# A change to a kernel

A Trainium2 kernel in Tile. Each change is traced through the code before it is run; then its result is given, and at the end why.

## The reference

~~~python
import numpy as np
import jax
import jax.numpy as jnp
def _softmax(x, axis=-1):
    return jax.nn.softmax(x, axis=axis)
def _gelu(x):
    return jax.nn.gelu(x, approximate=True)
def _silu(x):
    return jax.nn.silu(x)
def _sigmoid(x):
    return jax.nn.sigmoid(x)
def _layernorm(x, axis=-1, eps=1e-05):
    m = jnp.mean(x, axis=axis, keepdims=True)
    v = jnp.var(x, axis=axis, keepdims=True)
    return (x - m) / jnp.sqrt(v + eps)
def _scatter_add(tgt, idx, src, axis=0):
    return tgt.at[idx].add(src)
def _segment_sum(src, seg, n):
    return jax.ops.segment_sum(src, seg, n)
kernel_name = 'mk_gnn_preln_d1_gnn_r8_ca77dd'
def setup_inputs(seed: int=0):
    np.random.seed(seed)
    _w = jnp.asarray
    def _rec_inputs():
        import jax
        import jax.numpy as jnp
        _gk = jax.random.key(seed)
        x = -0.000202 + 1 * jax.random.normal(jax.random.fold_in(_gk, 1), (6250, 128), jnp.float32)
        src = jax.random.randint(jax.random.fold_in(_gk, 2), (200000,), 0, 6250, jnp.int32)
        dst = jnp.minimum((6250 * jax.random.uniform(jax.random.fold_in(_gk, 3), (200000,)) ** 2.0).astype(jnp.int32), 49999)
        _o = jnp.argsort(dst, stable=True)
        src = src[_o]
        dst = dst[_o]
        edge_attr_20 = jax.random.uniform(jax.random.fold_in(_gk, 11), (200000, 20), jnp.float32, 0.0, 1)
        edge_weight1 = jax.random.uniform(jax.random.fold_in(_gk, 13), (200000, 1), jnp.float32, 0.0, 1)
        return (x, src, dst, edge_attr_20, edge_weight1)
    x, src, dst, edge_attr_20, edge_weight1 = _rec_inputs()
    def _L0_gnn_setup():
        import jax, jax.numpy as jnp
        import numpy as np
        N_ATOMS = 6250
        N_PAIRS = 200000
        F = 128
        NF = 128
        RBF = 20
        LOG2 = float(np.log(2.0))
        def shifted_softplus(x):
            return jax.nn.softplus(x) - LOG2
        key = jax.random.key(seed)
        ks = jax.random.split(key, 12)
        inv = lambda n: 1.0 / np.sqrt(n)
        return {'atomic_embedding': jax.random.normal(ks[0], (N_ATOMS, F), jnp.float32), 'pair_indices': jax.random.randint(ks[1], (2, N_PAIRS), 0, N_ATOMS, jnp.int32), 'f_ij': jax.random.uniform(ks[2], (N_PAIRS, RBF), jnp.float32), 'f_ij_cutoff': jax.random.uniform(ks[3], (N_PAIRS, 1), jnp.float32), 'W_in': jax.random.normal(ks[4], (F, NF), jnp.float32) * inv(F), 'W_f1': jax.random.normal(ks[5], (RBF, NF), jnp.float32) * inv(RBF), 'b_f1': jnp.zeros((NF,), jnp.float32), 'W_f2': jax.random.normal(ks[6], (NF, NF), jnp.float32) * inv(NF), 'b_f2': jnp.zeros((NF,), jnp.float32), 'W_o1': jax.random.normal(ks[7], (NF, F), jnp.float32) * inv(NF), 'b_o1': jnp.zeros((F,), jnp.float32), 'W_o2': jax.random.normal(ks[8], (F, F), jnp.float32) * inv(F), 'b_o2': jnp.zeros((F,), jnp.float32)}
    _L0_gnn_all = _L0_gnn_setup()
    _L0_gnn_in = {k: v for k, v in _L0_gnn_all.items() if k in ('W_in', 'W_f1', 'b_f1', 'W_f2', 'b_f2', 'W_o1', 'b_o1', 'W_o2', 'b_o2')}
    del _L0_gnn_all
    return {'x': x, 'src': src, 'dst': dst, 'edge_attr_20': edge_attr_20, 'edge_weight1': edge_weight1, 'L0_gnn_W_in': _L0_gnn_in['W_in'], 'L0_gnn_W_f1': _L0_gnn_in['W_f1'], 'L0_gnn_b_f1': _L0_gnn_in['b_f1'], 'L0_gnn_W_f2': _L0_gnn_in['W_f2'], 'L0_gnn_b_f2': _L0_gnn_in['b_f2'], 'L0_gnn_W_o1': _L0_gnn_in['W_o1'], 'L0_gnn_b_o1': _L0_gnn_in['b_o1'], 'L0_gnn_W_o2': _L0_gnn_in['W_o2'], 'L0_gnn_b_o2': _L0_gnn_in['b_o2']}
def reference(x, src, dst, edge_attr_20, edge_weight1, L0_gnn_W_in, L0_gnn_W_f1, L0_gnn_b_f1, L0_gnn_W_f2, L0_gnn_b_f2, L0_gnn_W_o1, L0_gnn_b_o1, L0_gnn_W_o2, L0_gnn_b_o2):
    import jax
    import jax.numpy as jnp
    def _L0_gnn_ref(atomic_embedding, pair_indices, f_ij, f_ij_cutoff, W_in, W_f1, b_f1, W_f2, b_f2, W_o1, b_o1, W_o2, b_o2):
        import jax, jax.numpy as jnp
        import numpy as np
        N_ATOMS = 6250
        N_PAIRS = 200000
        F = 128
        NF = 128
        RBF = 20
        LOG2 = float(np.log(2.0))
        def shifted_softplus(x):
            return jax.nn.softplus(x) - LOG2
        idx_i = pair_indices[0]
        idx_j = pair_indices[1]
        x = atomic_embedding @ W_in
        W_ij = shifted_softplus(f_ij @ W_f1 + b_f1) @ W_f2 + b_f2
        W_ij = W_ij * f_ij_cutoff
        x_ij = x[idx_j] * W_ij
        out = jax.ops.segment_sum(x_ij, idx_i, num_segments=N_ATOMS)
        return shifted_softplus(out @ W_o1 + b_o1) @ W_o2 + b_o2
    edge_index = jnp.stack([src, dst])
    h = jnp.maximum(_layernorm(x, axis=-1), 0.0)
    x = x + _L0_gnn_ref(h, edge_index, edge_attr_20, edge_weight1, L0_gnn_W_in, L0_gnn_W_f1, L0_gnn_b_f1, L0_gnn_W_f2, L0_gnn_b_f2, L0_gnn_W_o1, L0_gnn_b_o1, L0_gnn_W_o2, L0_gnn_b_o2)
    return x
_drawn_inputs = setup_inputs
def setup_inputs(seed=0):
    import zlib
    import numpy as np
    out = dict(_drawn_inputs(seed))
    spreads = {'L0_gnn_b_f1': (0.0, 0.1),
     'L0_gnn_b_f2': (0.0, 0.1),
     'L0_gnn_b_o1': (0.0, 0.1),
     'L0_gnn_b_o2': (0.0, 0.1)}
    factors = {}
    for name, (base, spread) in spreads.items():
        noise = np.random.default_rng([zlib.crc32(name.encode()), seed]).standard_normal(out[name].shape)
        drawn = base * np.exp(spread * noise) if base else spread * noise
        out[name] = jnp.asarray(drawn.astype(out[name].dtype))
    for name, factor in factors.items():
        out[name] = (out[name] * factor).astype(out[name].dtype)
    return out
~~~

## The kernel

This version passes the check below. Parts that the changes do not touch are left out, as marked.

~~~python
from contextlib import ExitStack
import concourse.bass as bass
import concourse.tile as tile
from concourse import mybir
from concourse._compat import with_exitstack
F32 = mybir.dt.float32
BF16 = mybir.dt.bfloat16
I32 = mybir.dt.int32
I16 = mybir.dt.int16
F16 = mybir.dt.float16
AF = mybir.ActivationFunctionType
ALU = mybir.AluOpType
AX = mybir.AxisListType
PSUM = bass.MemoryType.PSUM
DRAM = bass.MemoryType.DRAM
SP = mybir.EngineType.SP
EPS = 1e-5
P = 128
SC = 1024
SEG = 512
GRP = 16
# ... lines 22 to 34 stand in the diff
LCAP = 7
PW = 387
MW = 388
PREP_GAP = 9
TAIL_AHEAD = 5
WIN = 21
WSEG = 256
HB = 64
NR = 3 * WIN
NACC = 4
FPARTS = ((0, 3), (3, 2), (5, 1))
CQ = 16
EARLY_N = 256
ZMAX = 60.0
@with_exitstack
def tile_gnn(ctx: ExitStack, tc: tile.TileContext, x, fB, cT, srcT, srcr, dstr, win_, wf1, wf2, bias, bo1c, wo1,
             wo2, consts, ident, cmap, out, n_edges):
    nc = tc.nc
    N = out.shape[0]
    NP = x.shape[0]
    NB, RB, BE = fB.shape
    EP = NB * BE
    KF = 6 * RB
    K1 = KF + 3
    FE = RB * BE // P
    NSC = EP // SC
    HALF = NSC // 2
    spread = big(NSC)
    NCH = -(-n_edges // P)
    NQ = -(-NCH // 4)
    NPT = NP // P
    groups = node_groups(NP)
    tgroups = [(g * 512, min(4, (NP - g * 512) // P)) for g in range(-(-NP // 512))]
    NG = len(groups)
    caps = base_caps(NP, NSC)
    ACC_R = NP + P
    GN = NP // GRP
# ... lines 72 to 78 stand in the diff
    splain = [q for q in range(NQ) if q not in mpi]
    plain = {q: n for n, q in enumerate(splain)}
    NS = len(splain)
    LB, LE = listed(NS) if spread else (0, 0)
    CE = min(128, EP // P) if spread else EP // P
    CB = min(4 * NS + 64, EP // P) if spread else 0
    lend = splain[LE - 1] if LE else 0
    scat = [0] * (NQ + 60)
    for q in splain:
        scat[q + (2 if LB <= plain[q] < LE else 4)] += min(4, NCH - 4 * q)
    NW = (LE - LB) // SW
    LR = P * NW
    wend = [splain[LB + SW * (w + 1) - 1] for w in range(NW)]
    for w in range(NW):
        scat[wend[w] + 16] += 1
    for q in mpq[1::2] + mpq[-1:] * (len(mpq) % 2):
        scat[q + 10] += 1
    RET = max(120, sum(scat) - 64)
    ret_at = min(i for i in range(len(scat)) if sum(scat[:i + 1]) >= RET)
    cp = ctx.enter_context(tc.tile_pool(name="cp", bufs=1))
    dp = ctx.enter_context(tc.tile_pool(name="dp", bufs=1, space=DRAM))
    edge = ctx.enter_context(ExitStack())
    ld = edge.enter_context(tc.tile_pool(name="ld", bufs=3))
    wk = edge.enter_context(tc.tile_pool(name="wk", bufs=2))
    sp_ = edge.enter_context(tc.tile_pool(name="sp", bufs=4))
    ps = edge.enter_context(tc.tile_pool(name="ps", bufs=2, space=PSUM))
    accs = []
    for k in range(NACC):
        a_ = dp.tile([ACC_R + LR, P], F32, name=f"acc{k}")
        accs.append(a_)
    tab = dp.tile([NP * 3, P], BF16, name="tab")
    reld = dp.tile([NSC, SC], BF16, name="reld")
# ... lines 111 to 126 left out
    bo1_sb = cp.tile([P, 1], F32, name="bo1_sb")
    nbo1 = cp.tile([P, 1], F32, name="nbo1")
    srcT_sb = cp.tile([P, EP // P], I16, name="srcT_sb")
    wo1_sb = cp.tile([P, P], F32, name="wo1_sb")
    wo2_sb = cp.tile([P, P], F32, name="wo2_sb")
    accT = cp.tile([P, NP], F32, name="accT")
    zero = accT[:, :ACC_R // ZR]
    wgtb = cp.tile([P, 1], BF16, name="wgtb")
    iotw = cp.tile([P, GN // 2 + SLOTS], F16, name="iot")
    iot = iotw[:, GN // 2:]
    tri = cp.tile([P, P], BF16, name="tri")
    onesb = cp.tile([P, P], BF16, name="onesb")
    onesf = cp.tile([P, P], F32, name="onesf")
    thr = cp.tile([P, GRP - 1], F32, name="thr")
    ge = cp.tile([P, 4 * RKQ, GRP + 1], BF16, name="ge")
    dropT = cp.tile([P, EP // P], BF16, name="dropT")
    mos = []
    for i in range(2):
        mo_ = cp.tile([P, PW + 1], BF16, name=f"mo{i}")
        mos.append(mo_)
    rowid = con[:, 0:1]
    wgt = con[:, 1:2]
    wgt2 = con[:, 2:3]
    trash = con[:, 3:4]
    half = con[:, 4:5]
    lane = con[:, 13:14]
    off = con[:, 14:15]
    def zero_piece(eng, k, j, parts=1):
        v = accs[k][:ACC_R].rearrange("(p t) f -> p (t f)", p=P).rearrange("p (r e) -> r p e", r=ZR)
        w = ACC_R // ZR // parts
        for h in range(parts):
            eng.dma_start(v[j][:, h * w:(h + 1) * w], zero[:, :w])
    def zero_list(k, j):
        v = accs[k][ACC_R:].rearrange("(p t) f -> p (t f)", p=P)
        w = LR // ZL
        nc.sync.dma_start(v[:, j * w:(j + 1) * w], zero[:, :w])
    def rows(t, o, T):
        n = min(T, 2)
        return t[o:o + T * P, :].rearrange("(h p t) f -> p h (t f)", p=P, t=n)
    def wide(t, T):
        return t.rearrange("p (h t) f -> p h (t f)", t=min(T, 2))
    def nodes(t, o, T):
        return t[:, o:o + T * P].rearrange("f (h p t) -> f h t p", p=P, t=min(T, 2))
    def tiles(t, T):
        return t[:, :T].rearrange("f (h t) p -> f h t p", t=min(T, 2))
    def xt_load(g):
        o, T = groups[g]
        nc.sync.dma_start(wide(x_sb[:, o // P:o // P + T], T), rows(x, o, T))
    pst = {}
    def prep_stat(g):
        o, T = groups[g]
        bn = wk.tile([P, 4, 6], F32, tag="bn", name="bn", bufs=1)
        mv = wk.tile([P, 4, 2], F32, tag="mv", name="mv", bufs=1)
        for t in range(T):
            nc.vector.bn_stats(bn[:, t], x_sb[:, o // P + t])
        for t in range(T):
            nc.vector.bn_aggr(mv[:, t], bn[:, t])
        var = wk.tile([P, 4], F32, tag="var", name="var", bufs=1)
        nc.vector.tensor_scalar(var[:, :T], mv[:, :T, 1], EPS, None, op0=ALU.add)
        pst[g] = {"mv": mv, "var": var}
    def prep_rs0(g):
        T = groups[g][1]
        r0 = wk.tile([P, 4], F32, tag="r0", name="r0", bufs=1)
        nc.scalar.activation(r0[:, :T], pst[g]["var"][:, :T], AF.Ln)
        nc.scalar.activation(r0[:, :T], r0[:, :T], AF.Exp, scale=-0.5)
        pst[g]["r0"] = r0
    def prep_norm(g):
        o, T = groups[g]
        rs = wk.tile([P, 4], F32, tag="rs", name="rs", bufs=1)
        r0 = pst[g]["r0"]
# ... lines 197 to 220 left out
            nc.tensor.matmul(xps[:, t, :], pst[g]["h"][:, t, :], win_sb, start=True, stop=True)
        pst[g]["xs"] = xps
    def prep_x1(g):
        T = groups[g][1]
        x3 = wk.tile([P, 2, 3, P], BF16, tag="x3", name="x3", bufs=1)
        nc.scalar.copy(x3[:, :T, 0], pst[g]["xs"][:, :T])
        pst[g]["x3"] = x3
    def prep_rm(g):
        T = groups[g][1]
        rm = wk.tile([P, 2, P], F32, tag="rm", name="rm", bufs=1)
        nc.vector.tensor_tensor(rm[:, :T], pst[g]["xs"][:, :T], pst[g]["x3"][:, :T, 0], op=ALU.subtract)
        pst[g]["rm"] = rm
    def prep_x2(g):
        T = groups[g][1]
        nc.scalar.copy(pst[g]["x3"][:, :T, 1], pst[g]["rm"][:, :T])
    def prep_x3(g):
        o, T = groups[g]
        w = T * P
        x3 = pst[g]["x3"]
        nc.vector.tensor_tensor(x3[:, :T, 2], pst[g]["rm"][:, :T], x3[:, :T, 1], op=ALU.subtract)
        tab_write(g)
    def tab_write(g):
        o, T = groups[g]
        nc.sync.dma_start(tab[o * 3:(o + T * P) * 3, :].rearrange("(p t k) f -> p t k f", t=T, k=3),
                          pst[g]["x3"][:, :T])
        del pst[g]
    def fb_load(b):
        t_ = ld.tile([P, FE], F32, tag="fb", name="fb", bufs=2)
        nc.sync.dma_start(t_, fB[b].rearrange("r e -> (r e)").rearrange("(p e) -> p e", p=P))
        fst[b] = {"f": t_}
    def fb_1(b):
# ... lines 252 to 260 stand in the diff
    def fb_3(b):
        nc.scalar.copy(fst[b]["f3"][:, 1], fst[b]["fr"])
    def fb_4(b):
        f3 = fst[b]["f3"]
        nc.vector.tensor_tensor(f3[:, 2], fst[b]["fr"], f3[:, 1], op=ALU.subtract)
        nc.sync.dma_start(fsd[b].rearrange("g (p e) -> p g e", p=P), f3)
        del fst[b]
    def load_sc(s):
        n = min(SC, NQ * SEG - s * SC)
        pp, hh, nh = s % HALF, s // HALF, n // SEG
        top = caps[s]
        ft = fts[s % len(fts)]
        b, o = s * SC // BE, s * SC % BE
        for g, m in FPARTS:
            nc.sync.dma_start(ft[g * RB:(g + m) * RB, :n],
                              fsd[b, :m].rearrange("g (r e) -> (g r) e", r=RB)[:, o:o + n])
        rb = ld.tile([P, SEG], BF16, tag="rb", name="rb")
        for j in range(nh):
            nc.sync.dma_start(rb[j * HB:(j + 1) * HB], reld[s:s + 1, j * SEG:(j + 1) * SEG].to_broadcast([HB, SEG]))
        wn = ld.tile([P, 2, P], BF16, tag="wn", name="wn")
        _, regs = nc.values_load_multi_w_load_instructions(
            base_i[pp:pp + 1, hh, 0:2 * nh], engines=[SP], min_val=0, max_val=top,
            skip_runtime_bounds_check_because="clamped on the chip to [0, top]")
        for k in range(2 * nh):
            j, c = divmod(k, 2)
            nc.sync.dma_start(wn[j * HB:j * HB + NR, c, :], tab[bass.ds(regs[k] * 3, NR), :])
        loads[s] = (ft, rb, wn)
    def s1_pe(q):
        ft = loads[q // 2][0]
        j = q % 2
        z = ps.tile([P, 512], F32, tag="A", name="z", bufs=4)
        nc.tensor.matmul(z, ws, ft[:K1, j * SEG:(j + 1) * SEG], start=True, stop=True)
# ... lines 293 to 297 left out
    def s1_ln(q):
        a = st[q]["a"]
        nc.scalar.activation(a, a, AF.Ln, bias=half, scale=0.5)
# ... lines 301 to 309 left out
    def sb_load(k):
        qs = splain[2 * k:2 * k + 2]
        t_ = ld.tile([P, 2 * SEG], I16, tag="sb", name="sb", bufs=4)
        for j, q in enumerate(qs):
# ... lines 314 to 316 left out
            o = q % 2 * SEG
            nc.sync.dma_start(t_[:, j * SEG:(j + n) * SEG],
                              src16[q // 2:q // 2 + 1, o:o + n * SEG].to_broadcast([P, n * SEG]))
        sbs[k] = t_
    def plainq(q):
        return q not in mpi and not LB <= plain[q] < LE
    def s1_eq(q):
# ... lines 324 to 327 left out
        v = sbs[n // 2][:, n % 2 * SEG:(n % 2 + 1) * SEG]
# ... lines 329 to 366 left out
    def l_index(w):
# ... lines 368 to 380 left out
        ji = sp_.tile([P, 4 * SW], I32, tag="lji", name="lji", bufs=2)
# ... lines 382 to 405 left out
    def l_load(j):
        t_ = wk.tile([P, NACC, P], F32, tag="f3", name="lm", bufs=2)
        lst["m", j] = t_
        for k in range(NACC):
            o = l_base(j)
            nc.sync.dma_start(t_[:, k], accs[k][o:o + P, :])
    def l_start(j):
        mp["L", j] = {"so": idl[:, j:j + 1]}
    def l_dg(j):
        dg = wk.tile([P, P], F32, tag="h", name="ldg", bufs=1)
        nc.scalar.mul(dg, idt, idl[:, j:j + 1])
        mp["L", j]["dg"] = dg
    def l_same(j):
        eq = wk.tile([P, P], F32, tag="rm", name="leq", bufs=1)
        nc.vector.tensor_scalar(eq, mp["L", j].pop("row")[:, :P], idl[:, j:j + 1], None, op0=ALU.is_equal)
        mp["L", j]["eq"] = eq
    def l_sum(j):
        t = ps.tile([P, 512], F32, tag="B", name="lsum", bufs=4)
        for k in range(NACC):
            nc.tensor.matmul(t[:, :P], mp["L", j]["eq"], lst["m", j][:, k], start=(k == 0), stop=(k == NACC - 1))
        nc.tensor.matmul(t[:, P:P + 1], mp["L", j]["eq"], wgt, start=True, stop=True)
        mp["L", j]["sum"] = t
    def l_copy(j):
        s = sp_.tile([P, 132], F32, tag="os", name="os", bufs=4)
        nc.scalar.copy(s[:, :P + 1], mp["L", j].pop("sum")[:, :P + 1])
        mp["L", j]["os"] = s
    def l_ji(j):
        jd = sp_.tile([P, 2], F32, tag="ojd", name="ojd", bufs=3)
        nc.vector.tensor_scalar(jd[:, 0:1], idl[:, j:j + 1], trash, None, op0=ALU.subtract)
        nc.vector.scalar_tensor_tensor(jd[:, 1:2], mp["L", j]["os"][:, P:P + 1], wgt2, jd[:, 0:1], op0=ALU.is_lt,
                                       op1=ALU.mult)
        mp["L", j]["jd"] = jd
# ... lines 438 to 503 left out
    def s3_ji(q):
        if not plainq(q):
            return
        ji = sp_.tile([P, 4], I32, tag="ji", name="ji")
# ... lines 508 to 527 left out
    def rank_group(r):
        qs = mpq[RKQ * r:RKQ * r + RKQ]
        nc4 = 4 * len(qs)
        srcf = wk.tile([P, 4 * RKQ], F32, tag="srcf", name="srcf", bufs=1)
        o = 4 * (NS + RKQ * r)
# ... lines 533 to 537 left out
        G = wk.tile([P, 4 * RKQ, GRP], BF16, tag="G", name="G", bufs=1)
        nc.vector.tensor_tensor(G[:, :nc4], ge[:, :nc4, :GRP], ge[:, :nc4, 1:], op=ALU.subtract)
        cnt = wk.tile([P, 4 * RKQ], F32, tag="cnt", name="cnt", bufs=1)
        nc.vector.tensor_reduce(cnt[:, :nc4], ge[:, :nc4, 1:GRP], axis=AX.X, op=ALU.add)
        loc = wk.tile([P, 4 * RKQ], F32, tag="loc", name="loc", bufs=1)
        nc.vector.scalar_tensor_tensor(loc[:, :nc4], cnt[:, :nc4], float(-GN), srcf, op0=ALU.mult, op1=ALU.add)
        ext = wk.tile([P, 4 * RKQ, 3], BF16, tag="ext", name="ext")
# ... lines 545 to 555 left out
    def rank_count(r):
# ... lines 557 to 560 left out
    def rank_own(r):
        n = rk[r]["n"]
        pr = wk.tile([P, 4 * RKQ, GRP], F32, tag="pr", name="pr", bufs=1)[:, :n]
        nc.vector.tensor_tensor(pr, rk[r]["ps"][:, :n * GRP].rearrange("p (x g) -> p x g", g=GRP), rk[r]["G"],
                                op=ALU.mult)
        rank = wk.tile([P, 4 * RKQ], F32, tag="rank", name="rank", bufs=1)[:, :n]
        nc.vector.tensor_reduce(rank, pr, axis=AX.X, op=ALU.add)
        ov = wk.tile([P, 4 * RKQ], BF16, tag="ov", name="ov", bufs=1)[:, :n]
# ... lines 569 to 574 left out
    def rank_slot(r):
# ... lines 576 to 578 left out
        a = wk.tile([P, 4 * RKQ], F32, tag="ra", name="ra", bufs=1)[:, :n]
        nc.vector.scalar_tensor_tensor(a, rk[r]["cnt"], float(CAP), rk[r]["rank"], op0=ALU.mult, op1=ALU.add)
        t = wk.tile([P, 4 * RKQ], F32, tag="rt", name="rt", bufs=1)
# ... lines 582 to 586 left out
        pos = wk.tile([P, 4 * RKQ], F32, tag="pos", name="pos")
        nc.vector.scalar_tensor_tensor(pos[:, :n], tn, 4096.0, a, op0=ALU.mult, op1=ALU.add)
        o = 4 * (NS + RKQ * r)
        nc.vector.tensor_copy(dropT[:, o:o + n], tn)
        rk[r] = {"pos": pos, "ext": rk[r]["ext"]}
    def perm_oh(q):
        r, j = divmod(mpi[q], RKQ)
        pm = wk.tile([P, 4, SLOTS], BF16, tag="pm", name="pm")
        for c in range(4):
            nc.vector.tensor_scalar(pm[:, c], iot[:, :SLOTS], rk[r]["pos"][:, 4 * j + c:4 * j + c + 1], None,
                                    op0=ALU.is_equal)
        mp.setdefault(q, {})["pm"] = pm
# ... lines 599 to 609 left out
    def part_ext(q):
        r, j = divmod(mpi[q], RKQ)
        nc.scalar.copy(mp[q]["pt"][:, :, 3 * P:PW], rk[r]["ext"][:, 4 * j:4 * j + 4])
    def permute(q, s):
        t = ps.tile([P, 512], F32, tag="B", name="pq", bufs=4)
        for c in range(4):
            nc.tensor.matmul(t[:, :PW], mp[q]["pm"][:, c, s * P:(s + 1) * P], high(mp[q]["pt"][:, c:c + 1, :PW])[:, 0],
# ... lines 617 to 621 left out
    def over_pe(q):
        qs = mpq[mpi[q] // 2 * 2:mpi[q] + 1]
        t = ps.tile([P, 512], F32, tag="B", name="po", bufs=4)
        for c in range(4):
            for h, p in enumerate(qs):
                nc.tensor.matmul(t[h * OVC:(h + 1) * OVC, :PW], mp[p]["pm"][:, c, GRP * CAP:],
# ... lines 628 to 655 left out
    def over_sum(q):
# ... lines 657 to 661 left out
        mp[q]["sum"] = t
    def over_copy(q):
        s = sp_.tile([P, 132], F32, tag="os", name="os", bufs=4)
        nc.scalar.copy(s[:, :P + 4], mp[q].pop("sum")[:, :P + 4])
# ... lines 666 to 669 left out
    def over_int(q):
        ji = sp_.tile([P, 1], I32, tag="oji", name="oji", bufs=2)
# ... lines 672 to 675 left out
    def unit_oh(r, s, h):
        qs = round_quads(mpq, r)
# ... lines 678 to 683 left out
    def unit_pe(r, s):
# ... lines 685 to 688 left out
        qs = round_quads(mpq, r)
# ... lines 690 to 696 left out
    def unit_evac(r, s):
        for g, t in enumerate(un.pop((r, s))):
            o = (4 * s + g) * GN
            v = accT[:, o:o + GN]
# ... lines 701 to 717 left out
    def load_idx(s, lo, hi, tag, **kw):
        dst_sb = wk.tile([HALF, hi - lo], I32, tag=tag, name="dst_sb", **kw)
        nc.sync.dma_start(dst_sb, dstr[s * HALF:(s + 1) * HALF, lo:hi])
        src_i = wk.tile([HALF, hi - lo], I32, tag=tag, name="src_i", **kw)
        nc.sync.dma_start(src_i, srcr[s * HALF:(s + 1) * HALF, lo:hi])
        idx[s, lo] = (dst_sb, src_i)
    def c_load(b):
        n = min(4 * CQ, EP // P - 4 * CQ * b)
        t_ = ld.tile([P, 4 * CQ], F32, tag="cb", name="cb", bufs=2)
        nc.sync.dma_start(t_[:, :n], cT[:, 4 * CQ * b:4 * CQ * b + n])
        late["c", b] = t_
    def src_cols(a, b):
        t_ = wk.tile([P, b - a], I32, tag="f3", name="srci", bufs=2)
        nc.sync.dma_start(t_, srcT[:, a:b])
        late["srci"] = t_
    def src_narrow(a, b, eng):
        eng.tensor_copy(srcT_sb[:, a:b], late["srci"])
    def src_cast(s, lo, hi, eng, tag, **kw):
        s16 = wk.tile([HALF, hi - lo], I16, tag=tag, name="s16", **kw)
        eng.tensor_copy(s16, idx[s, lo][1])
        nc.sync.dma_start(src16[s * HALF:(s + 1) * HALF, lo:hi], s16)
    with tc.manual_schedule():
        nc.scalar.preload_act_table_set("natural_log_exp_and_others")
        nc.gpsimd.memset(zero, 0.0)
# ... lines 742 to 751 left out
        fb_load(0)
        nc.scalar.dma_start(idt, ident)
        load_idx(0, 0, SC, "pm")
# ... lines 755 to 764 left out
        base_i = cp.tile([HALF, 2, SC // WSEG], I32, name="base_i")
        ext = cp.tile([HALF, 6], F32, name="ext")
# ... lines 767 to 773 left out
        nc.vector.memset(ge[:, :, GRP:], 0.0)
        nc.vector.tensor_scalar(tri, iot[:, :P], lane, None, op0=ALU.is_gt)
        nc.vector.tensor_scalar(thr, iot[:, 1:GRP], float(GN), None, op0=ALU.mult)
        def split3(dst, src, rows, c0, tag):
            p = wk.tile([rows, 3, P], BF16, tag="e", name=f"{tag}_parts", bufs=3)
            r = wk.tile([rows, P], F32, tag="xc", name=f"{tag}_rem")
            nc.vector.tensor_copy(p[:, 0], src)
            nc.vector.tensor_tensor(r, src, p[:, 0], op=ALU.subtract)
            nc.vector.tensor_copy(p[:, 1], r)
            nc.vector.tensor_tensor(p[:, 2], r, p[:, 1], op=ALU.subtract)
            nc.vector.tensor_scalar(dst, p[:, 0], con[:rows, c0:c0 + 1], None, op0=ALU.mult)
            for k in range(1, 3):
                nc.vector.scalar_tensor_tensor(dst, p[:, k], con[:rows, c0 + k:c0 + k + 1], dst, op0=ALU.mult,
                                               op1=ALU.add)
        def rel(s, lo, hi, tag, **kw):
            dst_sb = idx[s, lo][0]
            k0, k1 = lo // WSEG, hi // WSEG
            b_ = base_i[:, s, k0:k1]
            nc.vector.tensor_scalar(b_, dst_sb[:, ::WSEG], con[:HALF, 5 + s:6 + s], 0.0, op0=ALU.min, op1=ALU.max)
            rel_f = wk.tile([HALF, hi - lo], F32, tag="f3", name="rel_f", bufs=2)
            nc.vector.tensor_tensor(
                rel_f.rearrange("p (h e) -> p h e", e=WSEG), dst_sb.rearrange("p (h e) -> p h e", e=WSEG),
                b_.unsqueeze(2).to_broadcast([HALF, k1 - k0, WSEG]), op=ALU.subtract)
            rel_b = wk.tile([HALF, hi - lo], BF16, tag=tag, name="rel_b", **kw)
            nc.vector.tensor_scalar(rel_b, rel_f, 255.0, None, op0=ALU.min)
            nc.sync.dma_start(reld[s * HALF:(s + 1) * HALF, lo:hi], rel_b)
            return rel_f
        def rel_ext(k, rel_f):
            nc.vector.tensor_reduce(ext[:, k:k + 1], rel_f, axis=AX.X, op=ALU.max)
            nc.vector.tensor_reduce(ext[:, 3 + k:4 + k], rel_f, axis=AX.X, op=ALU.min)
        prep_stat(0)
        prep_rs0(0)
# ... lines 806 to 812 stand in the diff
        fb_3(0)
        fb_4(0)
        rel0 = rel(0, 0, SC, "pt")
        prep_x1(0)
        prep_rm(0)
        prep_x2(0)
        prep_x3(0)
        src_cast(0, 0, SC, nc.gpsimd, "pt")
        ws = cp.tile([K1, P], BF16, name="ws")
        split3(ws, w1f, K1, 7, "w1")
        load_sc(0)
        b2p = cp.tile([P, P], BF16, name="b2p")
        split3(b2p, bf, P, 10, "b2")
        b2rep = cp.tile([P, 4, P], BF16, name="b2rep")
        nc.gpsimd.tensor_copy(b2rep, b2p.unsqueeze(1).to_broadcast([P, 4, P]))
        for j in range(ZR * 4 // 10, ZR):
            zero_piece(nc.gpsimd, 0, j)
        for j in range(ZR):
            zero_piece(nc.gpsimd, 1, j)
        ms = []
        for i in range(2):
            m_ = cp.tile([P, 4, 132], F32, name=f"m{i}")
            nc.vector.tensor_copy(m_[:, :, 128:129], wgt.unsqueeze(1).to_broadcast([P, 4, 1]))
            ms.append(m_)
        for mo_ in mos:
            nc.vector.tensor_copy(mo_[:, PW:PW + 1], wgt)
        idl = cp.tile([P, max(NW, 1)], F32, name="idl")
        iotl = cp.tile([P, P + LCAP], F16, name="iotl")
        nc.vector.tensor_scalar(iotl, iotw[:, GN // 2:GN // 2 + P + LCAP], float(LCAP - 1), None, op0=ALU.subtract)
        sb_load(0)
        if NQ > 2:
            load_sc(1)
        if NB > 1:
            fb_load(1)
        hooks = {}
        def at(i, point, fn, *a):
            hooks.setdefault((i, point), []).append((fn, a))
        def run(i, point):
            for fn, a in hooks.pop((i, point), []):
                fn(*a)
        at(1 if spread else 0, "D2", rel_ext, 0, rel0)
        if CE < EP // P:
            w = (CE + 4 * NS) // 2
            for i, a, b in ((9, CE, w), (11, w, 4 * NS), (13, CB, EP // P)):
                at(i, "L", src_cols, a, b)
                at(i + 1, "D2", src_narrow, a, b, nc.vector)
# ... lines 859 to 865 stand in the diff
            idx[1, k * SEG] = (t_[:, 0], t_[:, 1])
        def half_piece(k):
            lo, hi = k * SEG, (k + 1) * SEG
            r = rel(1, lo, hi, "x3", bufs=1)
            src_cast(1, lo, hi, nc.vector, "h", bufs=1)
            rel_ext(1 + k, r)
        for k in range(2):
            at(k + 1 if spread else 0, "L", half_load, k)
            at(2 * k + 3 if spread else 0, "D2", half_piece, k)
        for j in range(ZR):
            at(Z2[j] if spread else 0, "L", zero_piece, nc.sync, 2, j)
        for j in range(ZR):
            at(Z3[j] if spread else 0, "L", zero_piece, nc.sync, 3, j)
        for g in range(1, NG):
            if not spread:
                xt_load(g)
                for fn in (prep_stat, prep_rs0, prep_norm, prep_tp, prep_relu, prep_mm, prep_x1, prep_rm, prep_x2,
                           prep_x3):
                    fn(g)
                continue
            t0 = prep_start(g)
            at(t0 - 3, "L", xt_load, g)
            at(t0 - 1, "D2", prep_stat, g)
            at(t0, "A1", prep_rs0, g)
            at(t0, "D2", prep_norm, g)
            at(t0 + 1, "PE2", prep_tp, g)
            at(t0 + 2, "A0", prep_relu, g)
            at(t0 + 2, "PE2", prep_mm, g)
            at(t0 + 3, "A0", prep_x1, g)
            at(t0 + 3, "DM", prep_rm, g)
# ... lines 896 to 908 stand in the diff
            at(t0 + 1, "D2", fb_4, b)
        busy = units | {prep_start(g) + k for g in range(1, NG) for k in range(5)}
        mid = clear(NQ // 2, busy, 2) - 6 if spread else 0
        def late_loads():
            nc.sync.dma_start(bo2b, bias[1:2, :].to_broadcast([P, P]))
            nc.sync.dma_start(bo1_sb, bo1c)
            nc.sync.dma_start(wo1_sb, wo1)
            nc.sync.dma_start(wo2_sb, wo2)
        def late_bias():
            nc.vector.tensor_scalar(nbo1, bo1_sb, -1.0, None, op0=ALU.mult)
            bb = wk.tile([P, 1, P], F32, tag="rm", name="bb", bufs=1)
            nc.vector.tensor_copy(bb[:, 0], bo1_sb.to_broadcast([P, P]))
            bps = ps.tile([P, 4, P], F32, tag="B", name="bps", bufs=4)
            nc.tensor.matmul(bps[:, 0], bb[:, 0], wo2_sb, start=True, stop=True)
            late["bps"] = bps
        def late_add():
            nc.vector.tensor_tensor(bo2b, bo2b, late["bps"][:, 0], op=ALU.add)
        def bound_abs():
            t_ = wk.tile([K1, P], F32, tag="h", name="wabs", bufs=1)
            nc.scalar.activation(t_, w1f, AF.Abs)
            v_ = wk.tile([K1, P], F32, tag="rm", name="wsel", bufs=1)
            nc.vector.tensor_copy(v_, con[:K1, 15:16].to_broadcast([K1, P]))
            late["wabs"] = t_, v_
        def bound_sum():
            t_ = ps.tile([P, 512], F32, tag="B", name="gps", bufs=4)
            nc.tensor.matmul(t_[:, :P], late["wabs"][1], late["wabs"][0], start=True, stop=True)
            late["gps"] = t_
        def bound_max():
            nc.vector.tensor_reduce(zcol[:, 0:1], late["gps"][:, :P], axis=AX.X, op=ALU.max)
        def large_own():
            nc.vector.tensor_reduce(zcol[:, 1:2], fmax, axis=AX.X, op=ALU.max)
            nc.vector.scalar_tensor_tensor(zcol[:, 1:2], zcol[:, 1:2], 1.0, zcol[:, 0:1], op0=ALU.max, op1=ALU.mult)
            nc.vector.tensor_scalar(zcol[:, 2:3], zcol[:, 1:2], ZMAX, None, op0=ALU.is_gt)
        def large_any():
            t_ = ps.tile([P, 512], F32, tag="B", name="lps", bufs=4)
            nc.tensor.matmul(t_[:, 0:1], onesf, zcol[:, 2:3], start=True, stop=True)
            late["lps"] = t_
        def large_all():
            nc.vector.tensor_scalar(zcol[:, 3:4], late["lps"][:, 0:1], 0.0, None, op0=ALU.is_gt)
        def r0_load(g):
            o, T = tgroups[g]
            t_ = ld.tile([P, 4, P], F32, tag="fb", name="r0t", bufs=2)
            nc.sync.dma_start(wide(t_[:, :T], T), rows(accs[0], o, T))
            pst["r", g] = t_
# ... lines 953 to 958 left out
        def r0_add(g):
            o, T = tgroups[g]
            v = nodes(accT, o, T)
            nc.vector.tensor_tensor(v, tiles(pst["p", g], T), v, op=ALU.add)
        def x_bias(t):
            n = min(4, NPT - t)
            v = x_sb[:, t:t + n]
            nc.vector.tensor_tensor(v, v, bo2b.unsqueeze(1).to_broadcast([P, n, P]),
                                    op=ALU.add)
        if spread:
            k = clear(mid + 9, busy, 2)
            at(k - 1, "D2", bound_abs)
            at(k, "PE2", bound_sum)
            at(k + 1, "D0", bound_max)
            k = clear(NQ - 1, busy, 2)
            at(k - 1, "D2", large_own)
            at(k, "PE2", large_any)
            at(k + 1, "D0", large_all)
        else:
            for fn in (bound_abs, bound_sum, bound_max):
                at(0, "D0", fn)
            for fn in (large_own, large_any, large_all):
                at(NQ + 1, "D0", fn)
        at(mid, "L", late_loads)
        at(mid + 6 if spread else 0, "PE2", late_bias)
        at(mid + 7 if spread else 0, "D0", late_add)
        for t in range(0, NPT, 4):
            i = mid + 8 * (t // 4) if spread else 0
            at(min(i + 9, NQ + 1), "D2", x_bias, t)
        r0_at = 0
        for g in range(len(tgroups)):
            i = clear(max(r0_at + 1, ret_at + 5), units)
            r0_at = i
            at(i - 2, "L", r0_load, g)
# ... lines 993 to 1004 stand in the diff
            if not LB <= 2 * k < LE:
                at(max(0, splain[2 * k] - 2), "L", sb_load, k)
        for w in range((LE - LB) // SW):
# ... lines 1008 to 1015 stand in the diff
                    at(i + k, "DM", l_eq, kk)
                i = clear(i + 2, units)
                at(i, "PE2", l_count, (LB + SW * w) // 4 + g)
                at(i + 1, "D0", l_dup, w, g)
            i += 1
            at(i, "D0", l_scan, w)
            i = clear(i, units)
            at(i, "PE2", l_before, w)
            at(i + 1, "D0", l_index, w)
            assert i + 1 <= splain[LB + SW * w] + 1
            at(i + 2, "D2", l_id, w)
            i = clear(i + 3, units)
            at(i, "PE2", l_place, w)
            at(i + 1, "D0", l_take, w)
            i = clear(wend[w] + 12, units)
            at(i, "L", l_start, w)
            at(i, "A0", l_dg, w)
            at(i, "PE2", over_row, ("L", w))
            at(i + 1, "D0", l_same, w)
            k = clear(i + 1, units)
            at(k - 1, "L", l_load, w)
            at(k, "PE2", l_sum, w)
            at(k + 1, "A0", l_copy, w)
            at(k + 1, "DM", l_ji, w)
            at(k + 1, "A2", over_int, ("L", w))
            at(k + 2, "S", over_scatter, ("L", w))
        if LE:
            for k in range(NACC):
                for j in range(ZL):
                    at((0, 3, 6, 9)[k] + j + 1, "L", zero_list, k, j)
        for q in mpq:
            at(q + 1, "D2", perm_oh, q)
            at(q + 2, "DR", part_rem, q, 1)
            at(q + 2, "DR", part_rem, q, 2)
            at(q + 2, "A2", part_ext, q)
            if q + 4 in units:
                for s in range(4):
                    at(q + 3, "PE2", permute, q, s)
                for s in range(4):
                    at(q + 3, "PE2", perm_out, q, s)
            else:
                for s in range(4):
                    at(q + 3 + s // 2, "PE2", permute, q, s)
                    at(q + 4 + s // 2, "A0", perm_out, q, s)
            if mpi[q] % 2 or q == mpq[-1]:
                k = mpq[mpi[q] + 1] + 1 if mpi[q] + 1 < len(mpq) else q + 3
                at(k, "PE1", over_pe, q)
                at(k, "PE1", over_out, q)
                at(q + 5, "DM", over_idx, q)
                at(q + 6, "A0", over_dg, q)
                k = clear(q + 6, units)
                at(k, "PE2", over_row, q)
                at(k + 1, "D0", over_eq, q)
                k = clear(q + 8, units)
                at(k, "PE2", over_sum, q)
                at(k + 1, "A0", over_copy, q)
                at(k + 1, "DM", over_ji, q)
                at(k + 1, "A2", over_int, q)
                at(k + 2, "S", over_scatter, q)
# ... lines 1075 to 1081 stand in the diff
        banked = (prep_tp, prep_mm, rank_count, rank_over, permute, over_pe, over_row, over_sum, late_bias, r0_tp,
                  l_count, l_sum, l_before, l_place)
        full = {-1: False}
        r0_end = r0_at
        s1_pe(0)
        for i in range(max(NQ + 7, last + 16, r0_end + 2, lend + 24)):
            if i % 2 == 0 and i // 2 + 2 <= (NQ - 1) // 2:
                load_sc(i // 2 + 2)
            run(i, "L")
            run(i, "D0")
            if i < NQ:
                s1_oh(i)
            run(i, "D1")
            if 0 <= i - 1 < NQ:
                s1_eq(i - 1)
            if 0 <= i - 1 < NQ:
                s2_pe_x(i - 1)
                s2_pe_w(i - 1)
            if i + 1 < NQ:
                s1_pe(i + 1)
            if i < NQ:
                s1_exp(i)
                s1_ln(i)
            if 0 <= i - 3 < NQ and not full[i - 1]:
                s3_copy(i - 3, 0)
                s3_copy(i - 3, 1)
            run(i, "A0")
            if 0 <= i - 4 < NQ:
                s3_ji(i - 4)
            run(i, "A1")
            if 0 <= i - 1 < NQ:
                s2_copy(i - 1)
# ... lines 1114 to 1120 left out
            full[i] = sum(fn in banked for fn, _ in hooks.get((i, "PE2"), [])) > 2
# ... lines 1122 to 1126 left out
            run(i, "PE2")
            run(i, "A2")
            run(i, "D2")
# ... lines 1130 to 1138 left out
    flagf = cp.tile([HALF, 6], F32, name="flagf")
# ... lines 1140 to 1142 left out
    nc.tensor.matmul(fps[:, 0:6], onesc[:HALF], flagf, start=True, stop=True)
# ... lines 1144 to 1147 left out
    flagi = cp.tile([1, 3], I32, name="flagi")
# ... lines 1149 to 1152 left out
    with tc.For_i(0, redo, 1):
        anew = nc.values_load(flagi[:, 1:2], min_val=0, max_val=1, skip_runtime_bounds_check_because="0 or 1")
        with tc.For_i(0, anew, 1):
            nc.vector.memset(accT, 0.0)
# ... lines 1157 to 1161 left out
        with tc.For_i(0, trips, 1) as ci:
            dcol = wk.tile([P, 1], I32, bufs=1, tag="dcol", name="dcol")
# ... lines 1164 to 1166 left out
            scol = wk.tile([P, 1], I32, bufs=1, tag="scol", name="scol")
# ... lines 1168 to 1171 left out
            cm = wk.tile([1, 1], I32, bufs=1, tag="cm", name="cm")
# ... lines 1173 to 1177 left out
            sb = wk.tile([P, P], I32, bufs=1, tag="oeq", name="fsb")
# ... lines 1179 to 1204 left out
            nc.scalar.activation(e, e, AF.Ln, bias=half, scale=0.5)
# ... lines 1206 to 1222 left out
            ji = wk.tile([P, 1], I32, bufs=1, tag="fji", name="fji")
# ... lines 1224 to 1227 left out
    la = ctx.enter_context(tc.tile_pool(name="la", bufs=TAIL_AHEAD + 2))
    tk = ctx.enter_context(tc.tile_pool(name="tk", bufs=3))
    pt = ctx.enter_context(tc.tile_pool(name="pt", bufs=2, space=PSUM))
    with tc.manual_schedule():
        tl = {}
        TG = len(tgroups)
        def t_load(g, k):
            o, T = tgroups[g]
            t_ = la.tile([P, 4, P], F32, tag=f"a{k}", name="ta_in")
            nc.sync.dma_start(wide(t_[:, :T], T), rows(accs[k], o, T))
            tl.setdefault(g, {})[k] = t_
# ... lines 1239 to 1252 left out
        def t_cp(g):
            o, T = tgroups[g]
            oT = tk.tile([P, 4, P], F32, tag="oT", name="oT")
            nc.vector.tensor_tensor(tiles(oT, T), tiles(tl[g]["tp"], T), nodes(accT, o, T), op=ALU.add)
# ... lines 1257 to 1262 left out
        def t_ln(g):
# ... lines 1264 to 1269 left out
            nc.scalar.activation(l[:, :w], e[:, :w], AF.Ln, bias=half, scale=0.5)
# ... lines 1271 to 1318 left out
                t_y(j - 3)
            if 0 <= j - 1 < TG:
                t_ln(j - 1)
            if 0 <= j - 4 < TG:
                t_out(j - 4)
def sorted_quads(nq):
    qs, q = [], MP0
    while q < nq - MPEND:
        qs.append(q)
        q += MPGAPS[(len(qs) - 1) % len(MPGAPS)]
    return qs if len(qs) % RND <= EXTRA else qs[:len(qs) // RND * RND]
def round_quads(qs, r):
    last = len(qs) // RND - 1
    return qs[r * RND:] if r == last else qs[r * RND:(r + 1) * RND]
def unit_slots(qs, r):
    if r == len(qs) // RND - 1:
        return [qs[-1] + 6 + 2 * s for s in range(4)]
    per, end = sum(MPGAPS), qs[RND * r + RND - 1] + 5
    return [i for i in range(end, end + 4 * per) if (i - MP0) % per in UOFF][:4]
def listed(ns):
    k = (ns - LEARLY - LLATE) // SW
    b = (ns - LLATE - SW * k) // 4 * 4
    return b, b + SW * k
def unit_its(qs):
    return {i for r in range(len(qs) // RND) for i in unit_slots(qs, r)}
def clear(i, busy, n=1):
    while any(i + k in busy for k in range(n)):
        i += 1
    return i
def node_groups(n):
    first = min(EARLY_N, n)
    return [(0, first // P)] + [(o, min(2, (n - o) // P)) for o in range(first, n, 256)]
# ... lines 1351 to 1357 stand in the diff
    caps = []
    for s in range(n_sc):
        ready = n
        if big(n_sc) or s < 2:
            for g in range(1, len(groups)):
                if prep_start(g) + 3 >= 2 * s - 4:
                    ready = groups[g][0]
                    break
        caps.append(ready - WIN)
    return caps
def _layout(inputs):
    import numpy as np
    p = "L0_gnn_"
    x = np.asarray(inputs["x"])
    src, dst = np.asarray(inputs["src"]), np.asarray(inputs["dst"])
    f, c = np.asarray(inputs["edge_attr_20"]), np.asarray(inputs["edge_weight1"])
    n, e = x.shape[0], src.shape[0]
    rb = f.shape[1]
    be = 4 * SC
    np_ = -(-n // P) * P
    ep = -(-e // be) * be
    pad = ep - e
    xp = np.pad(x, ((0, np_ - n), (0, 0)))
    fp = np.pad(f, ((0, pad), (0, 0)))
    srcp = np.concatenate([src, (np.arange(pad) * (n // P) % n).astype(src.dtype)])
    dstp = np.pad(dst, (0, pad), mode="edge")
    n_sc = ep // SC
    caps = np.array(base_caps(np_, n_sc), np.float32)
    lane = np.arange(P)
    con = np.zeros((P, 16), np.float32)
    con[:, 0] = lane % HB // 3
    con[:, 1] = np.power(3.0, 63.0 - lane)
# ... lines 1390 to 1398 left out
    mq = sorted_quads(nq)
# ... lines 1400 to 1446 left out
~~~

## The check

Each version is built for the chip and then run in the instruction-level simulator with its race detector on. The run must end, and the outputs must be finite and agree with the reference within bounds. A version can fail by a data race, a semaphore race, a deadlock, NaN or inf, wrong values, a read of memory that it has not written, or a refusal by the build. The simulator fills memory that was never written with NaN and refuses most reads of bytes that still belong to an earlier tile. Tile gives a tile its slot at its first write; tiles of one tag take their slots in the order in which the code first writes them, while other ready work may be reordered; a deadlock over slots is found when the kernel is built.

## Change 1, to the kernel above

~~~diff
--- before.py
+++ after.py
@@ -22,13 +22,13 @@
 CAP = 32
 OVC = 64
 SLOTS = GRP * CAP + OVC
-MP0 = 8
-MPGAPS = (2, 2, 2, 3)
+MP0 = 2
+MPGAPS = (2, 2, 2, 2, 2, 2, 2, 3)
 MPEND = 0
 RND = 8
 EXTRA = 0
 RKQ = 8
-UOFF = (2, 6)
+UOFF = (2, 6, 10, 14)
 SW = 16
 LEARLY = 8
 LLATE = 16
@@ -72,7 +72,7 @@
     ZR = 10 if ACC_R % 10 == 0 else 1
     ZL = 3
     K1_END, K2_END, K3_END = 2, 8, 140
-    Z2, Z3 = [0,0,1,1,2,2,3,3,4,4], [5+2*j for j in range(10)]
+    Z2, Z3 = [0,0,1,1,2,2,3,3,4,4], [5, 7, 9, 11, 13, 14, 16, 17, 19, 20]
     mpq = sorted_quads(NQ)
     mpi = {q: n for n, q in enumerate(mpq)}
     units = unit_its(mpq)
@@ -252,9 +252,8 @@
         f3 = wk.tile([P, 3, FE], BF16, tag="f3", name="f3", bufs=2)
         nc.scalar.copy(f3[:, 0], fst[b]["f"])
         fst[b]["f3"] = f3
-    def fb_max(b):
+    def fb_2(b):
         nc.vector.tensor_reduce(fmax[:, b:b + 1], fst[b]["f"], axis=AX.X, op=ALU.max, apply_absolute_value=True)
-    def fb_2(b):
         fr = wk.tile([P, FE], F32, tag="fr", name="fr", bufs=1)
         nc.vector.tensor_tensor(fr, fst[b]["f"], fst[b]["f3"][:, 0], op=ALU.subtract)
         fst[b]["fr"] = fr
@@ -806,7 +805,6 @@
         fb_1(0)
         prep_norm(0)
         prep_tp(0)
-        fb_max(0)
         fb_2(0)
         prep_relu(0)
         prep_mm(0)
@@ -859,7 +857,8 @@
         for b in range(1, -(-NQ // CQ)):
             at(CQ * b - CQ // 2, "L", c_load, b)
         def half_load(k):
-            t_ = wk.tile([HALF, 2, SEG], I32, tag="pm", name="half")
+            o = NP - 2 * (2 - k) * SEG
+            t_ = accT[:HALF, o:o + 2 * SEG].bitcast(I32).rearrange("p (a e) -> p a e", a=2)
             v = slice(k * SEG, (k + 1) * SEG)
             nc.sync.dma_start(t_[:, 0], dstr[HALF:2 * HALF, v])
             nc.sync.dma_start(t_[:, 1], srcr[HALF:2 * HALF, v])
@@ -896,13 +895,9 @@
             at(t0 + 3, "A2", prep_x2, g)
             at(t0 + 3, "D2", prep_x3, g)
         for b in range(1, NB):
-            t0 = 2
+            t0 = 2 if b == 1 else 8 * b - 8
             if b > 1:
-                t0 = 8 * b - 8
-                while (t0 - MP0 + 1) % sum(MPGAPS) not in UOFF:
-                    t0 -= 1
-                at(max(0, t0 - 6), "L", fb_load, b)
-            at(max(t0 - 3, 1), "D2", fb_max, b)
+                at(max(0, t0 - 3), "L", fb_load, b)
             at(t0, "A1", fb_1, b)
             at(t0, "D2", fb_2, b)
             at(t0 + 1, "A1", fb_3, b)
@@ -993,12 +988,12 @@
             at(i, "PE2", r0_tp, g)
             at(i + 1, "D0", r0_add, g)
         for r in range(-(-len(mpq) // RKQ)):
-            i = mpq[RKQ * r]
-            i = max(i, 6)
-            at(i - 6, "D2", rank_group, r)
-            at(i - 5, "PE2", rank_count, r)
-            at(i - 4, "D0", rank_own, r)
-            k = mpq[RKQ * r] if i == 6 else i - 2
+            i = max(mpq[RKQ * r], 5)
+            at(i - 5, "D2", rank_group, r)
+            k = clear(i - 4, units)
+            at(k, "PE2", rank_count, r)
+            at(k + 1, "D0", rank_own, r)
+            k = clear(k + 1, units)
             at(k, "PE2", rank_over, r)
             at(k + 1, "D0", rank_slot, r)
         for k in range(1, -(-NS // 2)):
@@ -1008,8 +1003,6 @@
             for g in range(4):
                 n = LB + SW * (w - 1) + 4 * g
                 i = splain[n] + 2 if w else 6 + 2 * g
-                while w and (i - MP0) % sum(MPGAPS) not in UOFF:
-                    i -= 1
                 for k in range(2):
                     kk = (LB + SW * w + 4 * g) // 2 + k
                     at(max(0, i + k - 2), "L", sb_load, kk)
@@ -1075,7 +1068,7 @@
         last = mpq[-1]
         for r in range(len(mpq) // RND):
             for s, k in enumerate(unit_slots(mpq, r)):
-                at(k - (1 if (k - MP0) % sum(MPGAPS) == UOFF[1] and k < last else 2), "D2", unit_oh, r, s, 0)
+                at(k - (1 if (k - MP0) % sum(MPGAPS) != UOFF[0] and k < last else 2), "D2", unit_oh, r, s, 0)
                 at(k - 1, "D2", unit_oh, r, s, 1)
                 at(k, "PE2", unit_pe, r, s)
                 at(k + 1, "D1", unit_evac, r, s)
@@ -1351,7 +1344,7 @@
 def big(n_sc):
     return n_sc >= 64
 def prep_start(g):
-    busy = unit_its(sorted_quads(4 * PREP_GAP * (g + 8)))
+    busy = unit_its(sorted_quads(4 * PREP_GAP * (g + 10)))
     return clear(7 + PREP_GAP * (g - 1), busy, 2) - 1
 def base_caps(n, n_sc):
     groups = node_groups(n)
~~~

### Trace

1. Hunks in order.
- `MP0`, `MPGAPS`, `UOFF`: the period becomes 17. This changes `mpq`, `units`, `NS`, `LE`, `NW`, `LR`, and so the shape of `accs` and the width in `zero_list`.
- `Z3`: zeroing of `accs[3]` ends at iteration 20.
- `fb_max` is folded into `fb_2` (definition and prologue call), touching `fmax` and tag `fb`.
- `half_load` lands in columns of `accT` instead of tag `pm`.
- The fb schedule moves (tags `fb`, `f3`, `fr`, DRAM `fsd`).
- The rank schedule moves (`srcT_sb`, `pos`, PSUM tag `B`).
- The `while` in the list schedule goes (tag `sb`, the `assert`).
- The `unit_oh` placement test changes.
- `prep_start` looks further ahead.

2. Sizes. NP = 6272, EP = 200704, NSC = 196, HALF = 98, NCH = 1563, NQ = 391, GN = 392, ACC_R = 6400, ZR = 10, `zero` = `accT[:, :640]`.
New `mpq`: 2+17r+{0,2,…,14}. For r = 22 this is 376…390, and 393 is past 391. That gives 184 quads, 184 % 8 = 0, NS = 207.
`listed(207)`: k = 183 // 16 = 11, b = (207−16−176) // 4 · 4 = 12. LB = 12, LE = 188, NW = 11, LR = 1408.
Old: period 9 from 8 gives 171 quads cut to 168, NS = 223, k = 199 // 16 = 12, LR = 1536.
Units: round 0 has end = 16+5 = 21, so 21, 25, 29, 33; later rounds repeat at offsets 2, 6, 10, 14; the last round uses 396…402.

3. Does `zero_list` still cover the list region? `v = accs[k][ACC_R:].rearrange("(p t) f -> p (t f)", p=P)` is [128, LR]. `w = LR // ZL`, and `ZL = 3` is an unchanged context line of the diff.
Old: w = 512 and 3·512 = 1536, full cover.
New: w = 1408 // 3 = 469. j = 0 writes 0:469, j = 1 writes 469:938, j = 2 writes 938:1407. Column 1407 is not written. With t = 11 rows per partition, that column is t = 10, f = 127. So element 127 of rows ACC_R+11p+10, p = 0…127, is left out in all four accumulators. `zero_piece` covers only `[:ACC_R]`. These 128 words per accumulator keep the NaN fill.

4. Who reads them? `l_load(j)` issues `nc.sync.dma_start(t_[:, k], accs[k][o:o + P, :])` for all four k, full rows. `l_base` and the scatter into the list rows are left out. With LR = P·NW each window owns 128 of these rows, and 128 rows of this region include about eleven with index ≡ 10 mod 11. An accumulating scatter keeps a NaN. A plain scatter clears it only if it writes that row in each of the four accumulators, and the zeroing exists because rows stay untouched.
`l_sum` runs `nc.tensor.matmul(t[:, :P], mp["L", j]["eq"], lst["m", j][:, k], ...)`, contracting over the 128 loaded rows. 0·NaN is NaN, so column 127 of every row of `lsum` is NaN. `l_copy` moves it to `os`, and `over_scatter` sends it to node rows, which `r0_load` and `t_load` read for the output. First trip: wend[0] = splain[27] = 51, clear(63) = 64, `l_load` at 64, `l_sum` at 65. The fault does not depend on the schedule.

5. `half_load`. k = 0 gives o = 6272 − 2048 = 4224, columns 4224:5248; k = 1 gives 5248:6272. Both are inside `accT` and disjoint from `zero` (0:640). The DMA is I32 to an I32 view on 98 partitions, no cast, legal on the sync queue. The writes are at 1 and 2 "L" and the reads by `half_piece` at 3 and 5 "D2", all through the name `accT`. `unit_evac` reaches these columns for s = 2 (3136:4704) at 30. Its body is left out; should it add rather than overwrite, indices below 6272 read as fp32 are subnormal and change nothing measurable.

6. `Z3` against `zero`. The first `unit_evac` is at 22 "D1" and writes column 0 onward. The last readers of `zero` in the main loop are `zero_piece` at 20 and `zero_list` at 9+2+1 = 12. All precede 22 in program order on one tile, so zeros are what is copied.

7. fb. `fb_2` still writes `fmax[:, b]` for b = 0 in the prologue and for b = 1…48 in hooks, long before `large_own`. For b = 2: load at 5, `fb_1` and `fb_2` at 8, `fb_4` at 9. `load_sc(4b)` is issued at 8b − 4 = 12. For b = 48: `fb_4` at 377, read at 380. Tag `f3` (2 slots): `f3`(1) lives 2–3 beside `rel_f` at 3; `f3`(2) lives 8–9 beside `srci` 9–10; `lm` lives one iteration. Two tenants at most in these cases.

8. Rank. r = 0: group at 0, count at 1, own at 2 "D0", over at 2 "PE2", slot at 3 "D0", and `perm_oh(2)` at 3 "D2" reads `pos` after it. r = 2 (q = 36): group 31, count 32, own 33, 33 is a unit so over is at 34, slot at 35, `perm_oh` at 37. Columns: r = 0 uses 828:860 and r = 1 uses 860:892 at iteration 14, both below CB = 892; their load is in lines left out. r = 2 starts at 892 and runs at 31, after `src_narrow` at 14.
Tag `pm`: the prologue's `dst_sb` and `src_i` are last read by `rel` and `src_cast` before the loop, so the slot is free at 3.

9. The `assert`. w = 0: g = 3 gives i = 14, then 15, and 16 ≤ splain[12]+1 = 23. w = 1: splain[24] = 45, i = 49, then 50 is a unit, so 51, and 52 ≤ splain[28]+1 = 53. In general i ≤ splain[n]+6, since units before the last round lie at least four apart, while four plain quads span 7 or 8. It holds on every trip.
Tag `sb` (4 slots): at 9 "L" five tiles are wanted. The slot comes from `l_eq` at 9 "DM", whose input was loaded at 7, so the load is only delayed.

10. Single-slot tags `h` and `rm`, shared by the prep and list stages. List starts fall at 64, 94, 124, 153, 183, 214. The nearest `prep_relu` are at 62, 91, 125, 154, 180, 215, and `prep_rm` one later. `ldg` lives within iteration i; `leq` lives from "D0" to "PE2" of i+1. At 124, 153 and 214 the prep tile comes one iteration after the list tile is consumed, so no two overlap.

11. `unit_oh` and `prep_start`. For k = 21 the offset is 2, so h = 0 is at 19; for k = 25 both halves are at 24, in order 0 then 1. The bodies are left out. `sorted_quads(396)` gives 186 quads cut to 184, equal to `mpq`; larger g differ only far beyond 214.

12. Weighing. The schedule changes close wherever their lines are printed; pressure on PSUM tag `B` rests on omitted lines and leaves a small chance of a build-time deadlock. The one fault certain from printed lines is step 3: LR = 1408 is not a multiple of `ZL`. The unwritten DRAM words hold NaN, are loaded at iteration 64 and spread through `l_sum`. The version is expected to fail by NaN; a report of the same load as a read of unwritten memory is the second possibility.

Verdict before the run: it produces NaN or inf (chance of passing: 10 in 100).

### Result

The version produced NaN or inf.

~~~text
NonfiniteError: acc0_72 has 12 nan elements, 0.0732421875%
~~~

## Trying a fix

Step 3 found this fault. `acc0_72` is likely `accs[0]` as read by step 4's 128×128 loads: 12 of 16384 elements is 0.0732421875%, and a window can hold twelve uncleared words. `zero_list` must cover LR even when ZL does not divide it; rounding up with a shortened last piece does that.

~~~diff
--- before.py
+++ after.py
@@ -159,6 +159,7 @@
     def zero_list(k, j):
         v = accs[k][ACC_R:].rearrange("(p t) f -> p (t f)", p=P)
-        w = LR // ZL
-        nc.sync.dma_start(v[:, j * w:(j + 1) * w], zero[:, :w])
+        w = -(-LR // ZL)
+        lo, hi = j * w, min((j + 1) * w, LR)
+        nc.sync.dma_start(v[:, lo:hi], zero[:, :hi - lo])
     def rows(t, o, T):
         n = min(T, 2)
~~~

The pieces become 0:470, 470:940 and 940:1408, so all 1408 columns in each accumulator are cleared, and 470 fits the 640 columns of `zero`. DMA count, order and space stay the same. `ACC_R // ZR` is exact. The build already succeeded; the remaining risk is a race or wrong value later than the first list load, hidden by the NaN, perhaps in a left-out body. A pass is the likelier outcome. Chance of passing: 84 in 100.

The patched version passed the check.

The pass confirms that clearing every column of the list region removes the NaN, and the check finds no second fault behind it; the patched version was not run on a chip. The patch cures the fault and gives up nothing of the change: same twelve DMAs, in the same places. The name `acc0_72` was matched to `accs[0]` only as likely, and the window that was read cannot be fixed, since `l_base` is left out.

## Why change 1 failed

The rule comes from the code and the check: a DRAM word must be written before it is read, and unwritten memory holds NaN. Before the change LR = 1536 = 3·512, and that exact division protected the same lines.

On a chip (not run) those words would hold stale HBM bytes, which `l_sum` likely adds into feature 127 of node sums.

The trace in hindsight. Step 3 decided the case and holds.

Step 4 rested on left-out lines (`l_base`, the scatter into list rows). Its "about eleven" is 11 or 12 by window, and the message counts 12. The message names `acc0`, so the check likely fired on the accumulator before the spread through `l_sum`. Since `l_base` is left out, the load at 64 is not confirmed as the one reported.

Steps 5, 8, 9, 10 and 11 also leaned on left-out lines. The failing run settles the build doubt of step 12: no deadlock was found. The pass of the patched version shows that the rest of the change meets the check.

To carry over. When schedule constants change a derived size such as `LR`, recompute it and test every unchanged `size // pieces` split of a zeroing loop for a remainder. Then find who reads the words that the remainder leaves unwritten.
